# A change to a kernel

A Trainium2 kernel in raw Bass for eight cores. Each change is traced through the code before it is run; then its result is given, and at the end why.

## The inputs

The reference program's inputs, by name, type and shape, before any split over the cores:

~~~text
x: float32 [8, 128, 256]
ctx_2048: float32 [8, 128, 256]
mask_1xSxS2_ff0: float32 [1, 128, 128]
L0_xattn_Wq: float32 [256, 2048]
L0_xattn_bq: float32 [2048]
L0_xattn_Wk: float32 [256, 512]
L0_xattn_bk: float32 [512]
L0_xattn_Wv: float32 [256, 512]
L0_xattn_bv: float32 [512]
L0_xattn_Wo: float32 [2048, 256]
L0_xattn_qn_w: float32 [128]
L0_xattn_kn_w: float32 [128]
L0_ffn_gate_weight: float32 [32, 256]
L0_ffn_gate_up_proj: float32 [32, 192, 256]
L0_ffn_down_proj: float32 [32, 256, 96]
L1_xattn_wq: float32 [256, 256]
L1_xattn_bq: float32 [256]
L1_xattn_wkv: float32 [512, 256]
L1_xattn_bkv: float32 [512]
L1_xattn_wp: float32 [256, 256]
L1_xattn_bp: float32 [256]
L1_ffn_gate_w: float32 [1024, 256]
L1_ffn_gate_b: float32 [1024]
L1_ffn_val_w: float32 [1024, 256]
L1_ffn_val_b: float32 [1024]
L1_ffn_out_w: float32 [256, 1024]
L1_ffn_out_b: float32 [256]
~~~

## The kernel

This version passes the check below. Parts that the changes do not touch are left out, as marked.

~~~python
from contextlib import ExitStack
import concourse.bass as bass
from concourse import mybir
P = 128
BANK = 512
F32 = mybir.dt.float32
F32R = mybir.dt.float32r
BF16 = mybir.dt.bfloat16
ALU = mybir.AluOpType
ACT = mybir.ActivationFunctionType
AX_X = mybir.AxisListType.X
CORES = 8
B, S, D = 8, 128, 256
KC = D // P
NH0, NKV0, HD0 = 16, 4, 128
GH = NH0 // NKV0
NE, TOPK, INTER = 32, 8, 96
THRESHOLD = 0.8
EG = 4
NG = NE // EG
GW = EG * INTER
GT = GW // P
NH1 = 16
HD1 = D // NH1
HC = P // HD1
HB = 4
VW = HD1 + 1
LAST1 = D - HB * HD1
HIDDEN = 4 * D
HALF = HIDDEN // 2
QUARTER = HIDDEN // 4
POOLS = 208
QUADRANT = 32
HP = QUADRANT // HD1
HT = HIDDEN // P
RND = 12582912.0
LN_EPS, RMS_EPS = 1e-5, 1e-6
WGU = 2 * KC * GW
WDN = GT * D
WM = WGU + WDN
LEAD = 4
SPLIT_DOWN = (1, 3, 4, 5, 6)
WHOLE_DOWN = tuple(g for g in range(NG) if g not in SPLIT_DOWN)
POOL_DOWN = 5
VECTOR_DOWN = tuple(g for g in SPLIT_DOWN if g != POOL_DOWN)
WARM_START, WARM_KEYS, WARM_QUERY, WARM_MAXIMA, WARM_NORM, WARM_PROBS, WARM_LAST, WARM_OUT, WARM_HIDDEN = 11, 1, 12, 6, 15, 2, 1, 6, 15
BQ0, BV0, QN, KN, BQ1, BK1 = (slice(a, a + n) for a, n in ((0, NH0), (16, NKV0), (20, 1), (21, 1), (22, KC), (24, KC)))
COLS = 26
BV1, BP, BG, BVAL, BO = (slice(a, a + n) for a, n in (
    (0, D), (D, D), (2 * D, HIDDEN), (2 * D + HIDDEN, HIDDEN), (2 * D + 2 * HIDDEN, D)))
ROWS = 3 * D + 2 * HIDDEN
K_MADE, K_SQ, K_SUMS, K_NORM, K_SCALED, K_TURNED, K_KEPT = range(1, 8)
SIGNALS = """
x_in ctx_in cols_in mask_in bk_in wk_in wv_in gate_in wkv1_in wqp_in bias1_in wf_in0 wf_in1 wf_in2 out_stored
ident ones bk_zeroed head_mask powers key_scale
vpe1 rstd1 xn1 x1_turned x1_kept vpe2 rstd2 xn2 x2_turned x2_kept vpe3 rstd3 vpe4 rstd4
keys0 v_made v_kept
q_made q_kept q_sq ssq q_eps q_norm scores scores_read maxima exps sums_inverted probs p_turned p_kept pv o_kept y0 x1_added
logits r_max ex comb x_hi x_lo wgu_hi wgu_lo0 wgu_lo1 wdn_hi wdn_lo wdn_lo_pool
gate_up silu gu weighed h_turned h_hi h_split h_kept down
k1_made k1_kept v1_made v1_kept v1_ready pair_mask keys1
wqp_scale wqp_ready wqp_turned wqp_kept wp_split units_zeroed
wsum gamma_made gamma_ready wf_raw wf_clipped wf_ready
x3_scale x3_ready x3_turned x3_kept q1_made q1_kept0 q1_kept1 s1 s1_max s1_exp p1_turned p1_kept0 p1_kept1
pv1 o1_made o1_by_127 o_ready o_turned o1_kept out1 x2_biased x3_added
x4_ready x4_turned x4_kept mm_gate mm_val gate_b_split val_biased gate_silu
h_inv h_ready0 h_ready1 hid_pool hid_dve hid_by_127 hid_turned hid_kept0 hid_kept1 ffn_out x3_biased done
chain
""".split()
def build(nc, io, out):
    with ExitStack() as ctx:
        room = ctx
        def sb(name, shape, dt=F32):
            return room.enter_context(nc.sbuf_tensor(name, shape, dt))
        psum = ctx.enter_context(nc.psum_tensor("psum", [P, 8 * BANK], F32))
        bank = [psum[:, i * BANK:(i + 1) * BANK] for i in range(8)]
        s = {n: ctx.enter_context(nc.semaphore(n)) for n in SIGNALS}
        wq_in = [ctx.enter_context(nc.semaphore(f"wq_in{g}")) for g in range(NKV0)]
        wo_in = [ctx.enter_context(nc.semaphore(f"wo_in{g}")) for g in range(NKV0)]
        wm_in = [ctx.enter_context(nc.semaphore(f"wm_in{g}")) for g in range(NG)]
        x = sb("x", [P, D])
        ctx_t = sb("ctx_t", [P, KC, S])
        cols = sb("cols", [P, COLS])
        mask = sb("mask", [P, S])
        gate_t = sb("gate_t", [P, KC, NE])
        wkv1 = sb("wkv1", [P, KC, 2 * D])
        wqp = sb("wqp", [P, 2 * KC, D])
        wm = sb("wm", [P, NG, WM])
        wf = sb("wf", [P, 3, KC * HIDDEN])
        bias1 = sb("bias1", [P, ROWS])
        ident = sb("ident", [P, P])
        ones = sb("ones", [P, P])
        pos_half = sb("pos_half", [P, 1])
        neg_half = sb("neg_half", [P, 4])
        head_mask = sb("head_mask", [P, HC])
        key_scale = sb("key_scale", [P, 1])
        pair_mask = sb("pair_mask", [P, HP])
        seen = sb("seen", [P, 2])
        wsum = sb("wsum", [P, 3])
        w_amax = sb("w_amax", [P, 2 * KC])
        w_scale = sb("w_scale", [P, 2 * KC])
        w_inv = sb("w_inv", [P, 2 * KC])
# ... lines 103 to 173 left out
        silu = sb("silu", [P, 2, GW])
        gu = sb("gu", [P, 3, GW])
        h0 = sb("h0", [P, 2, GW])
        h0_t = sb("h0_t", [P, 2, GW])
# ... lines 178 to 214 left out
        SA, SB, TURN, QA, QB, PT, OT, ACC = 0, 7, 2, 4, 5, 6, 3, 1
# ... lines 216 to 221 left out
        H_BANK = (0, 4, 5, 3)
        turned_quarter = lambda i: by_head(bank[H_BANK[i]][:, 0:QUARTER], QUARTER // P)
        turned_place = lambda i: hid_t[:, i * HT // 4:(i + 1) * HT // 4, :]
        LATE = 6
        block = ctx.enter_context(nc.Block())
        def wait_kept(engine, g):
            if g in SPLIT_DOWN:
                engine.wait_ge(s["h_split"], SPLIT_DOWN.index(g) + 1)
            else:
                engine.wait_ge(s["h_kept"], WHOLE_DOWN.index(g) + 1)
        def turned_bank(g):
            return bank[0] if g >= LEAD and g % 2 == 0 else bank[TURN]
        def down_place(g):
            if g < LEAD:
                return wdh[:, :], wdl[:, :]
            i, half = divmod(g - LEAD, 2)
            at = slice(half * WDN, (half + 1) * WDN)
            return wgh[:, i, at], wgl[:, i, at]
# ... lines 240 to 243 left out
        def _(sp):
# ... lines 245 to 258 left out
            for j in range(3):
                sp.dma_start(wf[:, j, :], io[("gate_w", "val_w", "out_w")[j]]).then_inc(s[f"wf_in{j}"], 16)
            for g in range(NG):
                sp.dma_start(wm[:, g, :], io["wm"][g]).then_inc(wm_in[g], 16)
            sp.dma_start(bias1[:, :], io["bias1"].partition_broadcast(P)).then_inc(s["bias1_in"], 16)
# ... lines 264 to 267 left out
        def _(pe):
            def turn(to, src, n, signal):
                for c in range(n):
                    last = nc.tensor.transpose(to[:, c * P:(c + 1) * P], src[:, c * P:(c + 1) * P], ident[:, :])
                last.then_inc(s[signal], 1)
            def keep_clock(n, to):
                for _ in range(n):
                    nc.tensor.matmul(to[:, 0:P], ones[:, :], ones[:, :], start=True, stop=True)
# ... lines 276 to 299 left out
            def values():
                pe.wait_ge(s["wv_in"], 16)
                for c in range(KC):
                    last = nc.tensor.matmul(bank[ACC], ctx_t[:, c, :], wkv0[:, 1, c, :], start=c == 0, stop=c == KC - 1)
                last.then_inc(s["v_made"], 1)
            def turn_keys():
                pe.wait_ge(s["keys0"], K_SCALED)
                turn(bank[PT], k_scaled, NKV0, "keys0")
            def sums_of_squares(g):
                pe.wait_ge(s["q_sq"], g + 1)
                if g >= 1:
                    pe.wait_ge(s["q_eps"], g)
                for r in range(GH):
                    h = g * GH + r
                    last = nc.tensor.matmul(bank[TURN][:, D + h:D + h + 1], q_sq[:, g % 2, r * S:(r + 1) * S], ones[:, 0:1],
                                            start=True, stop=True)
                last.then_inc(s["ssq"], 1)
# ... lines 317 to 326 left out
            def turn_probs(g):
                pe.wait_ge(s["probs"], g + 1)
                if g >= 1:
                    pe.wait_ge(s["p_kept"], g)
                turn(bank[PT], probn[:, g % 2], GH, "p_turned")
            def attend(g):
                pe.wait_ge(s["p_kept"], g + 1)
                if g == 0:
                    pe.wait_ge(s["v_kept"], 1)
                if g >= 1:
                    pe.wait_ge(s["o_kept"], g)
                nc.tensor.matmul(bank[OT], v[:, g * HD0:(g + 1) * HD0], p_t[:, g % 2], start=True, stop=True).then_inc(s["pv"], 1)
            def out_projection(g, first, end):
                pe.wait_ge(s["o_kept"], g + 1)
                pe.wait_ge(wo_in[g], 16)
                for r in range(first, end):
                    h = g * GH + r
                    last = nc.tensor.matmul(bank[ACC][:, 0:D], o_t[:, g % 2, r * S:(r + 1) * S], wo[:, h, :],
                                            start=h == 0, stop=h == NH0 - 1)
                if end == GH:
                    last.then_inc(s["y0"], 1)
            def keys1():
                pe.wait_ge(s["wkv1_in"], 16)
                pe.wait_ge(s["q_kept"], NKV0)
                for j in range(KC):
                    for c in range(KC):
                        last = nc.tensor.matmul(bank[QA][:, j * S:(j + 1) * S], wkv1[:, c, j * P:(j + 1) * P], ctx_t[:, c, :],
                                                start=c == 0, stop=c == KC - 1)
                last.then_inc(s["k1_made"], 1)
            def values1():
                for c in range(KC):
                    last = nc.tensor.matmul(bank[QB][:, 0:D], ctx_t[:, c, :], wkv1[:, c, D:2 * D], start=c == 0, stop=c == KC - 1)
                last.then_inc(s["v1_made"], 1)
# ... lines 360 to 388 left out
            def weight_sizes():
                pe.wait_ge(s["wsum"], 3)
                pe.wait_ge(s["scores_read"], NKV0)
                nc.tensor.matmul(bank[SB][:, 0:3], ones[:, :], wsum[:, :], start=True, stop=True).then_inc(s["gamma_made"], 1)
            pe.wait_ge(s["wqp_ready"], 1)
            pe.wait_ge(s["p_kept"], NKV0)
            for j in range(2):
                for r in range(KC):
                    for c in range(KC):
                        last = nc.tensor.transpose(bank[(SA, PT)[j]][:, c * D + r * P:c * D + (r + 1) * P],
                                                   wqp[:, j * KC + r, c * P:(c + 1) * P], ident[:, :])
                last.then_inc(s["wqp_turned"], 1)
            pe.wait_ge(s["xn2"], 1)
            pe.wait_ge(s["q_eps"], NKV0)
            turn(bank[TURN], xn, KC, "x2_turned")
            weight_sizes()
            pe.wait_ge(s["x1_added"], 1)
            nc.tensor.matmul(bank[ACC][:, 0:D], ident[:, :], x1[:, :], start=True, stop=False)
            pe.wait_ge(s["x2_kept"], 1)
            pe.wait_ge(s["gate_in"], 16)
            for c in range(KC):
                last = nc.tensor.matmul(bank[TURN][:, D:D + NE], xn_t[:, 1, c, :], gate_t[:, c, :], start=c == 0, stop=c == KC - 1)
            last.then_inc(s["logits"], 1)
            def gate_up(g):
                pe.wait_ge(wm_in[g], 16)
                if g == 0:
                    pe.wait_ge(s["o_kept"], NKV0)
                    pe.wait_ge(s["k1_kept"], 1)
                if g == 1:
                    pe.wait_ge(s["v1_kept"], 1)
                    pe.wait_ge(s["wqp_kept"], 2)
                if g == 2:
                    pe.wait_ge(s["gamma_ready"], 1)
                if g >= 3:
                    pe.wait_ge(s["gu"], g - 2)
                if g >= LEAD:
                    pe.wait_ge(s["x_lo"], 1)
                    pe.wait_ge(s["wgu_lo0"], g - LEAD + 1)
                    pe.wait_ge(s["wgu_lo1"], g - LEAD + 1)
                    for half in range(2):
                        for c in range(KC):
                            at = slice((half * KC + c) * GW, (half * KC + c + 1) * GW)
                            high, low = wgh[:, g % 2, at], wgl[:, g % 2, at]
                            to = gu_bank[g % 3][half][:, 0:GW]
                            nc.tensor.matmul(to, xh[:, c, :], high, start=c == 0, stop=False)
                            nc.tensor.matmul(to, xh[:, c, :], low, start=False, stop=False)
                            last = nc.tensor.matmul(to, xl[:, c, :], high, start=False, stop=c == KC - 1)
                    last.then_inc(s["gate_up"], 1)
                    return
                for half in range(2):
                    for c in range(KC):
                        at = (half * KC + c) * GW
                        last = nc.tensor.matmul(gu_bank[g % 3][half][:, 0:GW], xn_t[:, 1, c, :], wm[:, g, at:at + GW],
                                                start=c == 0, stop=c == KC - 1)
                last.then_inc(s["gate_up"], 1)
            def turn_hidden(g):
                pe.wait_ge(s["weighed"], g + 1)
                if g == 0:
                    pe.wait_ge(s["r_max"], 1)
                    pe.wait_ge(s["ex"], 1)
                if 1 <= g < LEAD:
                    wait_kept(pe, g - 1)
                if g > LEAD:
                    wait_kept(pe, g - 2)
                turn(turned_bank(g), h0[:, g % 2], GT, "h_turned")
            def down(g):
                wait_kept(pe, g)
                to = bank[ACC][:, 0:D]
                if g not in SPLIT_DOWN:
                    for t in range(GT):
                        at = WGU + t * D
                        last = nc.tensor.matmul(to, h0_t[:, g % 2, t * P:(t + 1) * P], wm[:, g, at:at + D],
                                                start=False, stop=g == NG - 1 and t == GT - 1)
                else:
                    if g == POOL_DOWN:
                        pe.wait_ge(s["wdn_lo_pool"], 1)
                    else:
                        pe.wait_ge(s["wdn_lo"], VECTOR_DOWN.index(g) + 1)
                    place = down_place(g)
                    for t in range(GT):
                        high, low = (w[:, t * D:(t + 1) * D] for w in place)
                        h_high, h_low = (h[:, g % 2, t * P:(t + 1) * P] for h in (hh, hl))
                        nc.tensor.matmul(to, h_high, high, start=False, stop=False)
                        nc.tensor.matmul(to, h_high, low, start=False, stop=False)
                        last = nc.tensor.matmul(to, h_low, high, start=False, stop=g == NG - 1 and t == GT - 1)
                last.then_inc(s["down"], 1)
            for g in range(LEAD):
                gate_up(g)
            for g in range(LEAD):
                turn_hidden(g)
                if g == LEAD - 1:
                    pe.wait_ge(s["gu"], LEAD + 2)
                    turn_hidden(LEAD)
                gate_up(g + LEAD)
                down(g)
            for g in range(LEAD, NG):
                if g + 1 < NG:
                    turn_hidden(g + 1)
                down(g)
            keep_clock(WARM_QUERY, bank[5])
            pe.wait_ge(s["x3_ready"], 1)
            turn(bank[TURN], x_dq, KC, "x3_turned")
            pe.wait_ge(s["x3_kept"], 1)
            pe.wait_ge(s["wqp_kept"], 2)
            for j in range(KC):
                for c in range(KC):
                    last = nc.tensor.matmul(q1_bank[j][:, 0:S], wqp_t[:, 0, c, j * P:(j + 1) * P], x3_t[:, c, :],
                                            start=c == 0, stop=c == KC - 1)
                last.then_inc(s["q1_made"], 1)
            def scores1(c):
                pe.wait_ge(s[f"q1_kept{c}"], 1)
                pe.wait_ge(s["keys1"], c + 1)
                for j in range(4):
                    rows = slice(j * QUADRANT, (j + 1) * QUADRANT)
                    last = nc.tensor.matmul(s1_bank[j][:, c * HP * S:(c + 1) * HP * S], q1_t[rows, c, :], kd[rows, c, :, :],
                                            start=True, stop=True)
                    if c == KC - 1:
                        last.then_inc(s["s1"], 1)
            def turn_probs1(j):
                pe.wait_ge(s["s1_exp"], j + 1)
                if j >= 2:
                    pe.wait_ge(s[f"p1_kept{j % 2}"], j // 2)
                for r in range(HB):
                    last = nc.tensor.transpose(p1_bank[j % 2][:, r * S:(r + 1) * S], prob1[:, j * HB + r, :], ident[:, :])
                last.then_inc(s["p1_turned"], 1)
            def attend1(j):
                pe.wait_ge(s[f"p1_kept{j % 2}"], j // 2 + 1)
                if j == 0:
                    pe.wait_ge(s["v1_ready"], 1)
                    pe.wait_ge(s["x2_biased"], 1)
                for r in range(HB):
                    h = j * HB + r
                    to = bank[ACC][:, h * VW:(h + 1) * VW] if j < 3 else bank[LATE][:, r * VW:(r + 1) * VW]
                    last = nc.tensor.matmul(to, p1_t[:, j, r * S:(r + 1) * S],
                                            v1b[:, h, :], start=True, stop=True)
                last.then_inc(s["pv1"], 1)
            for c in range(KC):
                scores1(c)
            keep_clock(WARM_MAXIMA, bank[TURN])
            turn_probs1(0)
            keep_clock(WARM_PROBS, bank[TURN])
            turn_probs1(1)
            attend1(0)
            turn_probs1(2)
            attend1(1)
            turn_probs1(3)
            attend1(2)
            keep_clock(WARM_LAST, bank[TURN])
            attend1(3)
            keep_clock(WARM_OUT, bank[5])
            pe.wait_ge(s["o_ready"], 1)
            turn(bank[TURN], whole, KC, "o_turned")
            pe.wait_ge(s["o1_kept"], 1)
            pe.wait_ge(s["wp_split"], 2)
            for part in (wp_hi, wp_lo):
                for c in range(KC):
# ... lines 545 to 579 left out
        def _(dve):
            steps = [0]
            def chained(ins):
                steps[0] += 1
                ins.then_inc(s["chain"], 1)
                dve.wait_ge(s["chain"], steps[0])
            def moments(n, src):
                i = n - 1
                chained(nc.vector.bn_stats(stats[:, i, :], src))
                chained(nc.vector.bn_aggr(mv[:, i, :], stats[:, i, :]))
            def variance(n):
                i = n - 1
                nc.vector.tensor_scalar(vpe[:, i:i + 1], mv[:, i, 1:2], LN_EPS, None, ALU.add).then_inc(s[f"vpe{n}"], 1)
            def normed(n, src):
                i = n - 1
                dve.wait_ge(s[f"rstd{n}"], 1)
                return nc.vector.tensor_scalar(xn[:, :], src[:, :], mv[:, i, 0:1], rstd[:, i:i + 1], ALU.subtract, ALU.mult)
# ... lines 597 to 624 left out
            def key_sums():
                dve.wait_ge(s["keys0"], K_SQ)
                chained(nc.vector.tensor_reduce(k_sum[:, 0, :], by_head(k_sq[:, :], NKV0), AX_X, ALU.add))
                nc.vector.tensor_scalar(k_sum[:, 1, :], k_sum[:, 0, :], HD0 * RMS_EPS, None, ALU.add).then_inc(s["keys0"], 1)
            def scale_keys():
                dve.wait_ge(s["keys0"], K_NORM)
                nc.vector.tensor_tensor(by_head(k_scaled[:, :], NKV0), by_head(bank[SA], NKV0), spread(k_norm[:, :], HD0),
                                        ALU.mult).then_inc(s["keys0"], 1)
            def keep_queries(g):
                dve.wait_ge(s["q_made"], g + 1)
                nc.vector.tensor_tensor(by_head(q_t[:, g, :], GH), by_head(q_bank[g % 2], GH),
                                        spread(cols[:, g * GH:(g + 1) * GH], S), ALU.add).then_inc(s["q_kept"], 1)
            def query_sums(g):
                dve.wait_ge(s["ssq"], g + 1)
                nc.vector.tensor_scalar(q_eps[:, heads(g)], bank[TURN][:, D + g * GH:D + (g + 1) * GH], HD0 * RMS_EPS, None,
                                        ALU.add).then_inc(s["q_eps"], 1)
# ... lines 641 to 652 left out
            def largest_scores(g):
                dve.wait_ge(s["scores_read"], g + 1)
                nc.vector.tensor_reduce(nmax[:, heads(g)], by_head(sc[:, g % 2], GH), AX_X, ALU.max, negate=True
                                        ).then_inc(s["maxima"], 1)
            def invert_sums(g):
                dve.wait_ge(s["exps"], g + 1)
                nc.vector.reciprocal(rinv[:, heads(g)], rsum[:, heads(g)]).then_inc(s["sums_inverted"], 1)
            def scales_of_wqp():
                dve.wait_ge(s["wqp_in"], 16)
                for j in range(2):
                    last = nc.vector.tensor_reduce(w_amax[:, j * KC:(j + 1) * KC], wqp[:, j * KC:(j + 1) * KC, :], AX_X, ALU.max,
                                                   apply_absolute_value=True)
                chained(last)
                chained(nc.vector.tensor_scalar(w_scale[:, :], w_amax[:, :], 1.0 / 127.0, 1e-8, ALU.mult, ALU.max))
                nc.vector.reciprocal(w_inv[:, :], w_scale[:, :]).then_inc(s["wqp_scale"], 1)
            def dequantised_wqp():
                dve.wait_ge(s["wqp_scale"], 1)
                for r in range(2 * KC):
                    last = nc.vector.tensor_scalar(wqp[:, r, :], wqp[:, r, :], w_inv[:, r:r + 1], RND, ALU.mult, ALU.add)
                chained(last)
                for r in range(2 * KC):
                    last = nc.vector.tensor_scalar(wqp[:, r, :], wqp[:, r, :], RND, w_scale[:, r:r + 1], ALU.subtract, ALU.mult)
                last.then_inc(s["wqp_ready"], 1)
            def keep_out(g):
                dve.wait_ge(s["pv"], g + 1)
                if g >= 2:
                    dve.wait_ge(s["y0"], g - 1)
                nc.vector.tensor_scalar(o_t[:, g % 2], bank[OT], cols[:, BV0][:, g:g + 1], None, ALU.add).then_inc(s["o_kept"], 1)
# ... lines 681 to 714 left out
            def gammas():
                dve.wait_ge(s["gamma_made"], 1)
                chained(nc.vector.tensor_scalar(gamma[:, :], bank[SB][:, 0:3], 1.0 / (D * HIDDEN), 1e-5, ALU.mult, ALU.max))
                nc.vector.reciprocal(ginv[:, :], gamma[:, :]).then_inc(s["gamma_ready"], 1)
            def low_x():
                dve.wait_ge(s["x_hi"], 1)
                nc.vector.tensor_tensor(xl[:, :, :], xn_t[:, 1], xh[:, :, :].bitcast(F32), ALU.subtract).then_inc(s["x_lo"], 1)
            gammas()
            nc.vector.memset(r_prob[:, NE:], -1.0)
            dve.wait_ge(s["logits"], 1)
            dve.wait_ge(s["rstd2"], 1)
            chained(nc.vector.tensor_reduce(r_max[:, :], bank[TURN][:, D:D + NE], AX_X, ALU.max, negate=True))
            nc.vector.tensor_tensor(r_max[:, :], r_max[:, :], rstd[:, 1:2], ALU.mult).then_inc(s["r_max"], 1)
            dve.wait_ge(s["ex"], 1)
            chained(nc.vector.reciprocal(r_inv[:, :], r_sum[:, :]))
            chained(nc.vector.tensor_scalar(r_prob[:, 0:NE], r_ex[:, :], r_inv[:, 0:1], None, ALU.mult))
            chained(nc.vector.max(top[:, :], r_prob[:, 0:NE]))
            chained(nc.vector.tensor_reduce(tsum[:, 0:1], top[:, :], AX_X, ALU.add))
            chained(nc.vector.tensor_scalar(tsum[:, 0:1], tsum[:, 0:1], 1e-12, None, ALU.max))
            chained(nc.vector.reciprocal(tinv[:, 0:1], tsum[:, 0:1]))
            chained(nc.vector.tensor_scalar(share[:, :], top[:, :], tinv[:, 0:1], None, ALU.mult))
            chained(nc.vector.tensor_tensor_scan(cum[:, :], share[:, :], share[:, :], 0.0, ALU.add, ALU.bypass))
            nc.vector.tensor_copy(kept[:, 0:1], top[:, 0:1])
            nc.vector.tensor_copy(find[:, 0:1], top[:, 0:1])
            nc.vector.tensor_scalar(left[:, 1:], cum[:, 0:TOPK - 1], THRESHOLD, 1.0, ALU.is_lt, ALU.subtract)
            chained(nc.vector.scalar_tensor_tensor(kept[:, 1:], cum[:, 0:TOPK - 1], THRESHOLD, top[:, 1:], ALU.is_lt, ALU.mult))
            nc.vector.tensor_tensor(find[:, 1:], kept[:, 1:], left[:, 1:], ALU.add)
            chained(nc.vector.tensor_reduce(tsum[:, 1:2], kept[:, :], AX_X, ALU.add))
            chained(nc.vector.tensor_scalar(tsum[:, 1:2], tsum[:, 1:2], 1e-12, None, ALU.max))
            chained(nc.vector.reciprocal(tinv[:, 1:2], tsum[:, 1:2]))
            nc.vector.tensor_tensor(tinv[:, 1:2], tinv[:, 1:2], rstd[:, 1:2], ALU.mult)
            chained(nc.vector.match_replace(rest[:, :], find[:, :], r_prob[:, :], -2.0))
            chained(nc.vector.tensor_tensor(sel[:, :], rest[:, 0:NE], r_prob[:, 0:NE], ALU.not_equal))
            nc.vector.scalar_tensor_tensor(comb[:, :], sel[:, :], tinv[:, 1:2], r_prob[:, 0:NE], ALU.mult, ALU.mult
                                           ).then_inc(s["comb"], 1)
            def gate_times_up(g):
                dve.wait_ge(s["silu"], g + 1)
                if g >= 3:
                    dve.wait_ge(s["weighed"], g - 2)
                nc.vector.tensor_tensor(gu[:, g % 3, :], silu[:, g % 2, :], gu_bank[g % 3][1][:, 0:GW], ALU.mult).then_inc(s["gu"], 1)
            def clipped_wf(j):
                dve.wait_ge(s["wf_raw"], j + 1)
                nc.vector.tensor_scalar(wf[:, j, :], wf[:, j, :], RND + 1.0, RND - 1.0, ALU.min, ALU.max).then_inc(s["wf_clipped"], 1)
            def ternary_wf(j):
                dve.wait_ge(s["wf_clipped"], j + 1)
                nc.vector.tensor_scalar(w_ffn[:, j, :], wf[:, j, :], RND, None, ALU.subtract).then_inc(s["wf_ready"], 1)
            def low_gate_up(g):
                dve.wait_ge(s["wgu_hi"], 2 * (g - LEAD) + 2)
                at = slice(WGU // 2, WGU)
                nc.vector.tensor_tensor(wgl[:, g % 2, at], wm[:, g, at], wgh[:, g % 2, at].bitcast(F32), ALU.subtract
                                        ).then_inc(s["wgu_lo1"], 1)
            def low_down(g):
                dve.wait_ge(s["wdn_hi"], SPLIT_DOWN.index(g) + 1)
                high, low = down_place(g)
                nc.vector.tensor_tensor(low, wm[:, g, WGU:], high.bitcast(F32), ALU.subtract).then_inc(s["wdn_lo"], 1)
            def low_hidden(g):
                dve.wait_ge(s["h_hi"], SPLIT_DOWN.index(g) + 1)
                nc.vector.tensor_tensor(hl[:, g % 2, :], turned_bank(g)[:, 0:GW], hh[:, g % 2, :].bitcast(F32), ALU.subtract
                                        ).then_inc(s["h_split"], 1)
            gate_times_up(0)
            low_x()
            clipped_wf(0)
            gate_times_up(1)
            ternary_wf(0)
            low_gate_up(LEAD)
            gate_times_up(2)
            low_gate_up(LEAD + 1)
            gate_times_up(3)
            low_down(1)
            gate_times_up(4)
            low_hidden(1)
            low_gate_up(LEAD + 2)
            clipped_wf(1)
            gate_times_up(5)
            low_gate_up(LEAD + 3)
            gate_times_up(6)
            low_down(3)
            low_hidden(3)
            low_hidden(4)
            low_down(4)
            gate_times_up(7)
            low_hidden(5)
            low_down(6)
            low_hidden(6)
            ternary_wf(1)
            dve.wait_ge(s["down"], NG)
            x2 = bank[ACC][:, 0:D]
            chained(normed_and_quantised(3, x2, 0, 1e-8))
            dve.wait_ge(s["x3_scale"], 1)
            nc.vector.tensor_scalar(x_dq[:, :], whole[:, :], RND, scale[:, 0:1], ALU.subtract, ALU.mult).then_inc(s["x3_ready"], 1)
            nc.vector.tensor_tensor(x2b[:, :], x2, bias1[:, BP], ALU.add).then_inc(s["x2_biased"], 1)
            clipped_wf(2)
            dve.wait_ge(s["q1_made"], 2)
            nc.vector.tensor_scalar(q1_t[:, 1, :], q1_bank[1][:, 0:S], cols[:, BQ1][:, 1:2], None, ALU.add).then_inc(s["q1_kept1"], 1)
            def largest1(j):
                dve.wait_ge(s["s1"], j + 1)
                nc.vector.tensor_reduce(nmax1[:, j * HB:(j + 1) * HB], by_head(s1_bank[j], HB), AX_X, ALU.max, negate=True
                                        ).then_inc(s["s1_max"], 1)
            def keep_probs1(j):
                dve.wait_ge(s["p1_turned"], j + 1)
                nc.vector.tensor_copy(p1_t[:, j, :], p1_bank[j % 2]).then_inc(s[f"p1_kept{j % 2}"], 1)
            def weighted_values(h, n, sums):
                part = sums[:, 0:n * VW].rearrange("p (h d) -> p h d", h=n)
                chained(nc.vector.reciprocal(rinv1[:, h:h + n], part[:, :, HD1]))
                nc.vector.tensor_tensor(by_head(o1[:, h * HD1:(h + n) * HD1], n), part[:, :, 0:HD1], spread(rinv1[:, h:h + n], HD1),
                                        ALU.mult).then_inc(s["o1_made"], 1)
            largest1(0)
            largest1(1)
            largest1(2)
            keep_probs1(0)
            largest1(3)
            keep_probs1(1)
            chained(nc.vector.memset(o1[:, D + 1:], 127.0 * 1e-8))
            keep_probs1(3)
            dve.wait_ge(s["pv1"], 3)
            weighted_values(0, NH1 - HB, bank[ACC])
            dve.wait_ge(s["o1_made"], 1)
            chained(nc.vector.tensor_reduce(o1[:, D:D + 1], o1[:, 0:LAST1], AX_X, ALU.max, apply_absolute_value=True))
            dve.wait_ge(s["pv1"], 4)
            weighted_values(NH1 - HB, HB, bank[LATE])
            dve.wait_ge(s["o1_made"], 2)
            chained(nc.vector.tensor_reduce(amax[:, 1:2], o1[:, LAST1:], AX_X, ALU.max, apply_absolute_value=True))
            chained(nc.vector.reciprocal(inv[:, 1:2], amax[:, 1:2]))
            dve.wait_ge(s["o1_by_127"], 2)
            nc.vector.tensor_scalar(whole[:, :], o1_127[:, :], inv[:, 1:2], RND, ALU.mult, ALU.add).then_inc(s["o_ready"], 1)
            scaled = nc.vector.tensor_scalar(scale[:, 1:2], amax[:, 1:2], 1.0 / 127.0, None, ALU.mult)
            ternary_wf(2)
            chained(scaled)
            dve.wait_ge(s["out1"], 1)
            nc.vector.scalar_tensor_tensor(x3[:, :], bank[0][:, 0:D], scale[:, 1:2], x2b[:, :], ALU.mult, ALU.add
                                           ).then_inc(s["x3_added"], 1)
            dve.wait_ge(s["x3_added"], 1)
            normed_and_quantised(4, x3[:, :], 2, 1e-5 / 127.0).then_inc(s["x4_ready"], 1)
            dve.wait_ge(s["rstd4"], 2)
            for j in range(2):
                last = nc.vector.scalar_tensor_tensor(unit[:, j:j + 1], amax[:, 2:3], rstd[:, 3:4], gamma[:, j:j + 1], ALU.mult, ALU.mult)
            chained(last)
            chained(nc.vector.reciprocal(inv_unit[:, :], unit[:, 0:1]))
            dve.wait_ge(s["units_zeroed"], 1)
            chained(nc.vector.tensor_copy(unit_hi[:, :], inv_unit[:, :]))
# ... lines 855 to 864 left out
            def hidden(half):
                dve.wait_ge(s["gate_silu"], half + 1)
                dve.wait_ge(s["val_biased"], half + 1)
                at = slice(half * HALF + POOLS, (half + 1) * HALF)
                nc.vector.tensor_tensor(hid[:, at], gate_s[:, at], val[:, at], ALU.mult).then_inc(s["hid_dve"], 1)
# ... lines 870 to 892 left out
        def _(act):
# ... lines 894 to 898 left out
            def keep_x(n):
                act.wait_ge(s[f"x{n}_turned"], 1)
                nc.scalar.activation(xn_t[:, n - 1], by_head(bank[TURN][:, 0:D], KC), ACT.Copy).then_inc(s[f"x{n}_kept"], 1)
            def keep_keys():
                act.wait_ge(s["keys0"], K_TURNED)
                act.wait_ge(s["key_scale"], 1)
                nc.scalar.activation(k_t[:, :], bank[PT], ACT.Copy, scale=key_scale[:, 0:1]).then_inc(s["keys0"], 1)
            def squares(g):
                act.wait_ge(s["q_kept"], g + 1)
                if g >= 2:
                    act.wait_ge(s["ssq"], g - 1)
                nc.scalar.activation(q_sq[:, g % 2], q_t[:, g], ACT.Square).then_inc(s["q_sq"], 1)
            def exps(g):
                act.wait_ge(s["maxima"], g + 1)
                if g >= 2:
                    act.wait_ge(s["probs"], g - 1)
                for r in range(GH):
                    h = g * GH + r
                    last = nc.scalar.activation(prob[:, g % 2, r * S:(r + 1) * S], sc[:, g % 2, r * S:(r + 1) * S], ACT.Exp,
                                                bias=nmax[:, h:h + 1], accum_out=rsum[:, h:h + 1])
                last.then_inc(s["exps"], 1)
            def keep_probs(g):
                act.wait_ge(s["p_turned"], g + 1)
                if g >= 2:
                    act.wait_ge(s["pv"], g - 1)
                nc.scalar.activation(p_t[:, g % 2], bank[PT], ACT.Copy).then_inc(s["p_kept"], 1)
            def keep_out(g):
                act.wait_ge(s["pv"], g + 1)
                if g >= 2:
                    act.wait_ge(s["y0"], g - 1)
                nc.scalar.activation(o_t[:, g % 2], bank[OT], ACT.Identity, bias=cols[:, BV0][:, g:g + 1]).then_inc(s["o_kept"], 1)
# ... lines 930 to 947 left out
            keep_probs(2)
            keep_probs(3)
            def sizes(j):
                act.wait_ge(s[f"wf_in{j}"], 16)
                act.wait_ge(s["q_made"], NKV0)
                if j == 2:
                    act.wait_ge(s["wsum"], 1)
                own = wq[:, j % 2 * KC:(j % 2 + 1) * KC]
                nc.scalar.activation(own, wf[:, j, :].rearrange("p (g c n) -> p g c n", g=KC, c=KC), ACT.Abs,
                                     accum_out=wsum[:, j:j + 1]).then_inc(s["wsum"], 1)
            act.wait_ge(s["k1_made"], 1)
            for c in range(KC):
                last = nc.scalar.activation(k1_t[:, c, :], bank[QA][:, c * S:(c + 1) * S], ACT.Identity, bias=cols[:, BK1][:, c:c + 1])
            last.then_inc(s["k1_kept"], 1)
            for j in range(3):
                sizes(j)
            act.wait_ge(s["v1_made"], 1)
            nc.scalar.activation(v1[:, :], bank[QB][:, 0:D], ACT.Copy).then_inc(s["v1_kept"], 1)
            keep_x(2)
            act.wait_ge(s["x2_kept"], 1)
            nc.scalar.activation(xh[:, :, :], xn_t[:, 1], ACT.Copy).then_inc(s["x_hi"], 1)
            for j in range(2):
                act.wait_ge(s["wqp_turned"], j + 1)
                nc.scalar.activation(wqp_t[:, j], by_head(bank[(SA, PT)[j]], KC), ACT.Copy).then_inc(s["wqp_kept"], 1)
            act.wait_ge(s["r_max"], 1)
            nc.scalar.activation(r_ex[:, :], bank[TURN][:, D:D + NE], ACT.Exp, bias=r_max[:, 0:1], scale=rstd[:, 1:2], accum_out=r_sum[:, 0:1]
                                 ).then_inc(s["ex"], 1)
            def silus(g):
                act.wait_ge(s["gate_up"], g + 1)
                if g >= 2:
                    act.wait_ge(s["gu"], g - 1)
                nc.scalar.activation(silu[:, g % 2, :], gu_bank[g % 3][0][:, 0:GW], ACT.Silu, scale=rstd[:, 1:2]).then_inc(s["silu"], 1)
            def keep_hidden(g):
                act.wait_ge(s["h_turned"], g + 1)
                if g >= 2:
                    act.wait_ge(s["down"], g - 1)
                if g not in SPLIT_DOWN:
                    nc.scalar.activation(h0_t[:, g % 2, :], turned_bank(g)[:, 0:GW], ACT.Copy).then_inc(s["h_kept"], 1)
                else:
                    nc.scalar.activation(hh[:, g % 2, :], turned_bank(g)[:, 0:GW], ACT.Copy).then_inc(s["h_hi"], 1)
            def high_gate_up(g, half):
                act.wait_ge(wm_in[g], 16)
                if g >= LEAD + 2:
                    act.wait_ge(s["gate_up"], g - 1)
                at = slice(half * WGU // 2, (half + 1) * WGU // 2)
                nc.scalar.activation(wgh[:, g % 2, at], wm[:, g, at], ACT.Copy).then_inc(s["wgu_hi"], 1)
            def high_down(g):
                act.wait_ge(wm_in[g], 16)
                if g == SPLIT_DOWN[1]:
                    act.wait_ge(s["down"], SPLIT_DOWN[0] + 1)
                if g >= LEAD:
                    act.wait_ge(s["gate_up"], LEAD + 3 + (g - LEAD) // 2)
                nc.scalar.activation(down_place(g)[0], wm[:, g, WGU:], ACT.Copy).then_inc(s["wdn_hi"], 1)
            def raw_wf(j):
                act.wait_ge(s["gamma_ready"], 1)
                nc.scalar.activation(wf[:, j, :], wf[:, j, :], ACT.Copy, bias=RND, scale=ginv[:, j:j + 1]).then_inc(s["wf_raw"], 1)
            raw_wf(0)
            silus(0)
            raw_wf(1)
            silus(1)
            high_gate_up(LEAD, 0)
            high_gate_up(LEAD, 1)
            silus(2)
            high_gate_up(LEAD + 1, 0)
            high_gate_up(LEAD + 1, 1)
            keep_hidden(0)
            silus(3)
            high_down(1)
            silus(4)
            high_gate_up(LEAD + 2, 0)
            high_gate_up(LEAD + 2, 1)
            keep_hidden(1)
            silus(5)
            keep_hidden(2)
            high_gate_up(LEAD + 3, 0)
            high_gate_up(LEAD + 3, 1)
            silus(6)
            high_down(3)
            keep_hidden(3)
            keep_hidden(4)
            high_down(4)
            high_down(5)
            silus(7)
            keep_hidden(5)
            high_down(6)
            keep_hidden(6)
            keep_hidden(7)
            raw_wf(2)
            nc.scalar.activation(seen[:, 0:1], ident[:, 0:1], ACT.Exp)
            act.wait_ge(s["down"], NG)
            act.wait_ge(s["bias1_in"], 16)
            nc.scalar.activation(gate_b[:, :], bias1[0:3 * QUADRANT, BG], ACT.Copy).then_inc(s["gate_b_split"], 1)
            nc.scalar.activation(wp_hi[:, :, :], wqp_t[:, 1], ACT.Copy).then_inc(s["wp_split"], 1)
            act.wait_ge(s["x3_turned"], 1)
            nc.scalar.activation(x3_t[:, :, :], by_head(bank[TURN][:, 0:D], KC), ACT.Copy).then_inc(s["x3_kept"], 1)
            act.wait_ge(s["q1_made"], 1)
            nc.scalar.activation(q1_t[:, 0, :], q1_bank[0][:, 0:S], ACT.Identity, bias=cols[:, BQ1][:, 0:1]).then_inc(s["q1_kept0"], 1)
            def exps1(j):
                act.wait_ge(s["s1_max"], j + 1)
                for r in range(HB):
                    h = j * HB + r
                    last = nc.scalar.activation(prob1[:, h, :], s1_bank[j][:, r * S:(r + 1) * S], ACT.Exp, bias=nmax1[:, h:h + 1])
                last.then_inc(s["s1_exp"], 1)
            for j in range(4):
                exps1(j)
            act.wait_ge(s["p1_turned"], 3)
            nc.scalar.activation(p1_t[:, 2, :], p1_bank[0], ACT.Copy).then_inc(s["p1_kept0"], 1)
            for n, at in ((1, slice(0, LAST1)), (2, slice(LAST1, D))):
                act.wait_ge(s["o1_made"], n)
                nc.scalar.activation(o1_127[:, at], o1[:, at], ACT.Copy, scale=127.0).then_inc(s["o1_by_127"], 1)
            act.wait_ge(s["o_turned"], 1)
            nc.scalar.activation(o1_t[:, :, :], by_head(bank[TURN][:, 0:D], KC), ACT.Copy, bias=-RND).then_inc(s["o1_kept"], 1)
            nc.scalar.activation(seen[:, 1:2], ident[:, 0:1], ACT.Silu)
            act.wait_ge(s["x4_turned"], 1)
            nc.scalar.activation(x4_t[:, :, :], by_head(bank[TURN][:, 0:D], KC), ACT.Copy, bias=-RND).then_inc(s["x4_kept"], 1)
            act.wait_ge(s["x4_turned"], 2)
            nc.scalar.activation(units_t[:, :], bank[TURN][0:3 * QUADRANT, 0:P], ACT.Copy).then_inc(s["x4_kept"], 1)
            for half in range(2):
                act.wait_ge(s["mm_gate"], half + 1)
                nc.scalar.activation(gate_s[:, half * HALF:(half + 1) * HALF], s1_bank[half], ACT.Silu, scale=unit[:, 0:1]
                                     ).then_inc(s["gate_silu"], 1)
            for half in range(2):
                at = slice(half * HALF, (half + 1) * HALF)
                act.wait_ge(s["hid_dve"], half + 1)
                act.wait_ge(s["hid_pool"], half + 1)
                nc.scalar.activation(hid_127[:, at], hid[:, at], ACT.Copy, scale=127.0).then_inc(s["hid_by_127"], 1)
            act.wait_ge(s["h_inv"], 1)
            act.wait_ge(s["hid_by_127"], 2)
            nc.scalar.activation(hid_rnd[:, 3 * QUARTER:], hid_127[:, 3 * QUARTER:], ACT.Copy, bias=RND, scale=inv[:, 3:4]
                                 ).then_inc(s["h_ready1"], 1)
            for i, quarter in ((0, 0), (2, 1)):
                act.wait_ge(s["hid_turned"], i + 1)
                nc.scalar.activation(turned_place(quarter), turned_quarter(quarter), ACT.Copy, bias=-RND).then_inc(s["hid_kept1"], 1)
        @block.gpsimd
        def _(pool):
            nc.gpsimd.memset(ident[:, :], 0.0).then_inc(s["ident"], 1)
            nc.gpsimd.memset(pos_half[:, :], 0.5).then_inc(s["powers"], 1)
            nc.gpsimd.memset(neg_half[:, :], -0.5).then_inc(s["powers"], 1)
            pool.wait_ge(s["ident"], 1)
            nc.gpsimd.affine_select(out=ident[:, :], in_=ident[:, :], compare_op=ALU.not_equal, fill=1.0,
                                    base=0, pattern=[[-1, P]], channel_multiplier=1).then_inc(s["ident"], 1)
            def inverse_std(n, count=1):
                i = n - 1
                pool.wait_ge(s[f"vpe{n}"], count)
                nc.gpsimd.tensor_tensor(rstd[:, i:i + 1], vpe[:, i:i + 1], neg_half[:, 0:1], ALU.pow).then_inc(s[f"rstd{n}"], 1)
            pool.wait_ge(s["powers"], 2)
            inverse_std(1)
            nc.gpsimd.memset(head_mask[:, :], float(HD1) ** -0.5).then_inc(s["head_mask"], 1)
            pool.wait_ge(s["head_mask"], 1)
            nc.gpsimd.affine_select(out=head_mask[:, :], in_=head_mask[:, :], compare_op=ALU.is_ge, fill=0.0,
                                    base=0, pattern=[[-HD1, HC]], channel_multiplier=1).then_inc(s["head_mask"], 1)
            pool.wait_ge(s["head_mask"], 2)
            nc.gpsimd.affine_select(out=head_mask[:, :], in_=head_mask[:, :], compare_op=ALU.is_ge, fill=0.0,
                                    base=HD1 - 1, pattern=[[HD1, HC]], channel_multiplier=-1).then_inc(s["head_mask"], 1)
            def query_norms(g):
                pool.wait_ge(s["q_eps"], g + 1)
                nc.gpsimd.tensor_tensor(q_norm[:, heads(g)], q_eps[:, heads(g)], neg_half[:, :], ALU.pow).then_inc(s["q_norm"], 1)
            def normed_probs(g):
                pool.wait_ge(s["sums_inverted"], g + 1)
                if g >= 2:
                    pool.wait_ge(s["p_turned"], g - 1)
                nc.gpsimd.tensor_tensor(by_head(probn[:, g % 2], GH), by_head(prob[:, g % 2], GH), spread(rinv[:, heads(g)], S),
                                        ALU.mult).then_inc(s["probs"], 1)
            pool.wait_ge(s["keys0"], K_SUMS)
            nc.gpsimd.tensor_tensor(k_norm[:, :], k_sum[:, 1, :], neg_half[:, :], ALU.pow).then_inc(s["keys0"], 1)
            query_norms(0)
            query_norms(1)
            query_norms(2)
            normed_probs(0)
            query_norms(3)
            normed_probs(1)
            normed_probs(2)
            normed_probs(3)
            def spread_keys(c):
                keys = k1_t[:, c, :].rearrange("p (o e) -> p o e", o=1).broadcast_to([P, HP, S])
                nc.gpsimd.tensor_tensor(kd[:, c], keys, spread(pair_mask[:, :], S), ALU.mult).then_inc(s["keys1"], 1)
            pool.wait_ge(s["pair_mask"], 1)
            pool.wait_ge(s["k1_kept"], 1)
            for c in range(KC):
                spread_keys(c)
            inverse_std(2)
            def weigh(g):
                pool.wait_ge(s["gu"], g + 1)
                if g == 0:
                    pool.wait_ge(s["comb"], 1)
                if g >= 2:
                    pool.wait_ge(s["h_turned"], g - 1)
                nc.gpsimd.tensor_tensor(by_head(h0[:, g % 2, :], EG), by_head(gu[:, g % 3, :], EG),
                                        spread(comb[:, g * EG:(g + 1) * EG], INTER), ALU.mult).then_inc(s["weighed"], 1)
            def low_gate_up(g):
                pool.wait_ge(s["wgu_hi"], 2 * (g - LEAD) + 1)
                at = slice(0, WGU // 2)
                nc.gpsimd.tensor_tensor(wgl[:, g % 2, at], wm[:, g, at], wgh[:, g % 2, at].bitcast(F32), ALU.subtract
                                        ).then_inc(s["wgu_lo0"], 1)
            def low_down(g):
                pool.wait_ge(s["wdn_hi"], SPLIT_DOWN.index(g) + 1)
                high, low = down_place(g)
                nc.gpsimd.tensor_tensor(low, wm[:, g, WGU:], high.bitcast(F32), ALU.subtract).then_inc(s["wdn_lo_pool"], 1)
            weigh(0)
            nc.gpsimd.memset(v1b[:, :, HD1:VW], 1.0)
            weigh(1)
            low_gate_up(LEAD)
            low_gate_up(LEAD + 1)
            weigh(2)
            low_gate_up(LEAD + 2)
            weigh(3)
            weigh(4)
            low_gate_up(LEAD + 3)
            weigh(5)
            weigh(6)
            low_down(POOL_DOWN)
            weigh(7)
            nc.gpsimd.memset(units[:, :], 0.0).then_inc(s["units_zeroed"], 1)
            pool.wait_ge(s["bias1_in"], 16)
            pool.wait_ge(s["v1_kept"], 1)
            nc.gpsimd.tensor_tensor(v1b[:, :, 0:HD1], by_head(v1[:, :], NH1), by_head(bias1[:, BV1], NH1), ALU.add).then_inc(s["v1_ready"], 1)
            def floor_and_inverse_std(n, i):
                pool.wait_ge(s[f"vpe{n}"], 1)
                nc.gpsimd.tensor_tensor(low[:, i:i + 1], low[:, i:i + 1], pos_half[:, :], ALU.pow).then_inc(s[f"rstd{n}"], 1)
                inverse_std(n, 2)
            floor_and_inverse_std(3, 0)
            pool.wait_ge(s["x3_ready"], 1)
            pool.wait_ge(s["wp_split"], 1)
            nc.gpsimd.tensor_tensor(wp_lo[:, :, :], wqp_t[:, 1], wp_hi[:, :, :].bitcast(F32), ALU.subtract).then_inc(s["wp_split"], 1)
            pool.wait_ge(s["wp_split"], 2)
            pool.wait_ge(s["gate_b_split"], 1)
            low_row = gate_b[QUADRANT:QUADRANT + 1, :]
            nc.gpsimd.tensor_tensor(low_row, bias1[QUADRANT:QUADRANT + 1, BG], low_row.bitcast(F32), ALU.subtract
                                    ).then_inc(s["gate_b_split"], 1)
            pool.wait_ge(s["gate_b_split"], 2)
            floor_and_inverse_std(4, 2)
            nc.gpsimd.tensor_tensor(x3b[:, :], x3[:, :], bias1[:, BO], ALU.add).then_inc(s["x3_biased"], 1)
            for half in range(2):
                pool.wait_ge(s["gate_silu"], half + 1)
                pool.wait_ge(s["val_biased"], half + 1)
                at = slice(half * HALF, half * HALF + POOLS)
                nc.gpsimd.tensor_tensor(hid[:, at], gate_s[:, at], val[:, at], ALU.mult).then_inc(s["hid_pool"], 1)
def lay_out(i):
    import numpy as np
    a = {n: np.asarray(w) for n, w in i.items()}
    def chunked(w):
        return w.reshape(-1, P, w.shape[1]).transpose(1, 0, 2)
    wq = chunked(a["L0_xattn_Wq"]).reshape(P, KC, NKV0, GH * HD0).transpose(2, 0, 1, 3)
    c, p = np.divmod(np.arange(D), P)
    own = (HB * (p // QUADRANT) + HP * c + p % QUADRANT // HD1) * HD1 + p % HD1
    wkv1 = np.concatenate([a["L1_xattn_wkv"][:D][own], a["L1_xattn_wkv"][D:]])
    cols = np.concatenate([
        a["L0_xattn_bq"].reshape(NH0, HD0).T, a["L0_xattn_bv"].reshape(NKV0, HD0).T,
        a["L0_xattn_qn_w"][:, None], a["L0_xattn_kn_w"][:, None],
        a["L1_xattn_bq"][own].reshape(KC, P).T, a["L1_xattn_bkv"][:D][own].reshape(KC, P).T], axis=1)
    gu = a["L0_ffn_gate_up_proj"]
    inner = [w.reshape(NG, GW, KC, P).transpose(0, 3, 2, 1).reshape(NG, P, KC * GW) for w in (gu[:, :INTER], gu[:, INTER:])]
    down = a["L0_ffn_down_proj"].transpose(0, 2, 1).reshape(NG, GT, P, D).transpose(0, 2, 1, 3).reshape(NG, P, GT * D)
    shared = {
        "wk0": chunked(a["L0_xattn_Wk"]), "wv0": chunked(a["L0_xattn_Wv"]), "wq": wq, "wo": chunked(a["L0_xattn_Wo"]),
        "bk": a["L0_xattn_bk"][None], "cols": cols, "mask": a["mask_1xSxS2_ff0"][0],
        "gate_t": chunked(a["L0_ffn_gate_weight"].T), "wm": np.concatenate([*inner, down], axis=2),
        "wkv1": chunked(wkv1.T),
        "wqp": np.concatenate([w.reshape(KC, P, D) for w in (a["L1_xattn_wq"][own], a["L1_xattn_wp"])]).transpose(1, 0, 2),
        "gate_w": chunked(a["L1_ffn_gate_w"].T).reshape(P, -1), "val_w": chunked(a["L1_ffn_val_w"].T).reshape(P, -1),
        "out_w": chunked(a["L1_ffn_out_w"].T).reshape(P, -1),
        "bias1": np.concatenate([a["L1_xattn_bkv"][D:], a["L1_xattn_bp"], a["L1_ffn_gate_b"], a["L1_ffn_val_b"], a["L1_ffn_out_b"]]),
    }
    shared = {f"in_{n}": np.ascontiguousarray(w) for n, w in shared.items()}
    return [{**shared, "in_x": np.ascontiguousarray(a["x"][b]), "in_ctx_t": np.ascontiguousarray(chunked(a["ctx_2048"][b].T))}
            for b in range(CORES)]
def kernel(**inputs):
    import numpy as np
    import concourse.bacc as bacc
    from concourse.bass_utils import run_bass_kernel_spmd
    nc = bacc.Bacc("TRN2", target_bir_lowering=False, num_devices=CORES)
    maps = lay_out(inputs)
    io = {n[3:]: nc.dram_tensor(n, w.shape, mybir.dt.from_np(w.dtype), kind="ExternalInput").ap() for n, w in maps[0].items()}
    out = nc.dram_tensor("out", (S, D), F32, kind="ExternalOutput").ap()
    build(nc, io, out)
    r = run_bass_kernel_spmd(nc, maps, core_ids=list(range(CORES)))
    return np.stack([r.results[b]["out"] for b in range(CORES)])
~~~

## The check

Each version is built for the chip and then run in the instruction-level simulator with its race detector on. The run must end, and the outputs must be finite and agree with the reference within bounds. A version can fail by a data race, a semaphore race, a deadlock, NaN or inf, wrong values, a read of memory that it has not written, or a refusal by the build. The simulator fills memory that was never written with NaN and refuses most reads of bytes that still belong to an earlier tile. The race detector takes semaphore waits and drains, with what follows from them, as order. Queue order serves between TensorE's matmuls and transposes, except in the row-tile case below; on another engine it does not order a compute instruction's write after an earlier compute instruction's read, whatever the distance. It also counts as data races, when nothing orders them, two engines on one PSUM bank and 32-partition quadrant, reads included; two matmuls from different row tiles of one tiling mode into one bank and quadrant; and two Pool instructions in which different Q7 cores both read or both write the same 16 partitions, the cores being counted from each operand's start partition. A wait on an engine's compute instruction covers its earlier compute instructions. Most reads of SBUF or PSUM bytes last written under another tensor's name are refused, padding included.

## Change 1, to the kernel above

~~~diff
--- before.py
+++ after.py
@@ -472,15 +472,14 @@
                         nc.tensor.matmul(to, h_high, low, start=False, stop=False)
                         last = nc.tensor.matmul(to, h_low, high, start=False, stop=g == NG - 1 and t == GT - 1)
                 last.then_inc(s["down"], 1)
-            for g in range(LEAD):
+            for g in range(LEAD - 1):
                 gate_up(g)
             for g in range(LEAD):
                 turn_hidden(g)
-                if g == LEAD - 1:
-                    pe.wait_ge(s["gu"], LEAD + 2)
-                    turn_hidden(LEAD)
-                gate_up(g + LEAD)
                 down(g)
+                gate_up(g + LEAD - 1)
+            gate_up(NG - 1)
+            turn_hidden(LEAD)
             for g in range(LEAD, NG):
                 if g + 1 < NG:
                     turn_hidden(g + 1)
~~~

### Trace

1. The hunks, in order.
 - `for g in range(LEAD - 1): gate_up(g)`: the TensorE prologue now issues gate_up 0, 1, 2 instead of 0 to 3. It touches `gu_bank[g % 3]` and semaphore `gate_up`.
 - In the LEAD loop, the `pe.wait_ge(s["gu"], LEAD + 2)` and early `turn_hidden(LEAD)` at g = 3 are removed.
 - `gate_up(g + LEAD)` before `down(g)` becomes `gate_up(g + LEAD - 1)` after it.
 - After the loop come `gate_up(NG - 1)` and `turn_hidden(LEAD)`. These touch bank 0, the h0 slots and `h_turned`.

2. New TensorE order, with LEAD = 4 and NG = 32 / 4 = 8: gu0, gu1, gu2, th0, down0, gu3, th1, down1, gu4, th2, down2, gu5, th3, down3, gu6, gu7, th4, then th5, down4 and so on. Each gate_up index from 0 to 7 is issued once and in ascending order, so the counts behind `gate_up` keep their meaning. Each turn_hidden is also issued once, in order.

3. Prologue. gu2 waits `gamma_ready` >= 1, which `gammas()` on VectorE supplies after `gamma_made`, issued earlier on TensorE by `weight_sizes()`. Nothing here depends on gu3.

4. Trip g = 0. th0 waits `weighed` >= 1, `r_max` and `ex`. `weigh(0)` needs `gu` >= 1, from `gate_times_up(0)`, which needs `silus(0)`, which needs `gate_up` >= 1. Does `down(0)` get its data before gu3? Group 0 is in WHOLE_DOWN = (0, 2, 7), so it waits `h_kept` >= 1, from `keep_hidden(0)`. ScalarE reaches that through raw_wf(0), silus(0), raw_wf(1), silus(1), high_gate_up(4) twice, silus(2), high_gate_up(5) twice. silus(2) needs `gate_up` >= 3 and `gu` >= 1; three gate_ups exist. The `if g >= LEAD + 2` wait does not apply to 4 or 5. `keep_hidden(0)` runs and down0 proceeds.

5. gu3 waits `gu` >= 1, already met, writes `gu_bank[0]`, and raises `gate_up` to 4. ScalarE's silus(3) waits `gate_up` >= 4 and `gu` >= 2; `gate_times_up(1)` on VectorE has run. Next high_down(1): g = 1 is neither `SPLIT_DOWN[1]` = 3 nor >= LEAD, so only `wm_in[1]` matters, and `wdn_hi` becomes 1.

6. Trip g = 1. th1 waits `weighed` >= 2 and `wait_kept(pe, 0)`, both satisfied, and raises `h_turned` to 2. Then TensorE enters `down(1)`. Group 1 is split, so `wait_kept` is `engine.wait_ge(s["h_split"], 1)`. The only increment printed is in `low_hidden`, whose first call is `low_hidden(1)`, and that waits `h_hi` >= 1. `h_hi` comes only from `keep_hidden` of a split group, first `keep_hidden(1)`.

7. Where does ScalarE stand? Its printed order is `silus(3)`, `high_down(1)`, `silus(4)`, `high_gate_up(LEAD + 2, 0)`, `high_gate_up(LEAD + 2, 1)`, `keep_hidden(1)`. `silus(4)` waits `gate_up` >= 5. So far gu0, gu1, gu2 and gu3 have incremented it: 4. The fifth increment is from gu4, which TensorE issues after `down(1)`.
 The ring: TensorE in down(1) waits `h_split` 1; VectorE's low_hidden(1) waits `h_hi` 1; ScalarE's keep_hidden(1) sits behind silus(4), which waits `gate_up` 5; gu4 sits behind down(1). VectorE is in fact already stopped one call earlier, at `gate_times_up(4)`, on `silu` >= 5.

8. Could anything else supply the missing count? `gate_up` is incremented only inside `gate_up(g)`, and `h_split` only in `low_hidden`; semaphore waits on an engine's stream hold what follows. In the former order gu4 came before down(0) and gu5 before down(1), so `gate_up` stood at 6 at this point. The cycle holds on every schedule.

9. Was an earlier race opened? `down(0)` adds to ACC, which no gate_up before it touches in a new order; TensorE queue order covers its own writes. gu3 rewrites `gu_bank[0]`: `gu` >= 1 means gate_times_up(0) has read the up bank, and that ran after `silu` >= 1, so silus(0) has read the gate bank. The TURN bank for th1 is held by `wait_kept(pe, 0)`. `wgh` writes for groups 4 and 5 use fresh slots. No earlier conflict appears.

10. Remaining places, beyond the stop. The removed `gu` >= 6 wait before th4 is covered at its new place: gu7 waits `gu` >= 5, and th4 waits `weighed` >= 5, so group 4 is weighed. th4 writes bank 0; whether `gu_bank` includes it cannot be seen in the printed lines, and this point is never reached.

11. Weighing: the left-out lines precede or follow this region and add no `gate_up` increment within the printed functions. The first and certain fault is the four-link cycle at down(1), so the forecast is that the run stops with TensorE, VectorE and ScalarE waiting for ever, and Pool stopping behind them at `weigh(4)`.

Verdict before the run: it deadlocks (chance of passing: 2 in 100).

### Result

The version deadlocked.

~~~text
DeadlockException: Deadlock detected!
simulate(): machine quiescent with 6 timeline(s) still parked — deadlock:
  Core 0: ACT waits for PE, PE waits for DVE, DVE waits for ACT.
  Core 0: ACT is stuck at I-1127 (EventSemaphore, just before kernel.py:978): gate_up (Sem168) is 4 and must be >= 5. PE I-361 (Matmult, kernel.py:435) would add 1, but comes 23 instructions after I-335, where PE is stuck; 3 more instructions would add to it.
  Core 0: PE is stuck at I-335 (EventSemaphore, just before kernel.py:471): h_split (Sem174) is 0 and must be >= 1. DVE I-853 (TensorTensor, kernel.py:771) would add 1, but comes 2 instructions after I-850, where DVE is stuck; 4 more instructions would add to it.
  Core 0: DVE is stuck at I-850 (EventSemaphore, just before kernel.py:753): silu (Sem169) is 4 and must be >= 5. ACT I-1128 (Activation, kernel.py:978) would add 1, but comes 1 instruction after I-1127, where ACT is stuck; 3 more instructions would add to it.
  Core 0: SP is stuck at I-81 (DMACopy, kernel.py:265): done (Sem237) is 0 and must be >= 1. DVE I-1013 (TensorScalarPtr, kernel.py:890) would add 1, but comes 97 instructions after I-850, where DVE is stuck.
  Core 0: PL is stuck at I-1300 (TensorTensor, kernel.py:1139): wgu_hi (Sem162) is 4 and must be >= 5. ACT I-1131 (Activation, kernel.py:992) would add 1, but comes 3 instructions after I-1127, where ACT is stuck; 3 more instructions would add to it.
~~~

## Why change 1 failed

Another version passed the same check. Against the failing version (the hunks that bear on the fault; one other is left out):

~~~diff
--- before.py
+++ after.py
@@ -39,6 +39,7 @@
 WDN = GT * D
 WM = WGU + WDN
 LEAD = 4
+AHEAD = 3
 SPLIT_DOWN = (1, 3, 4, 5, 6)
 WHOLE_DOWN = tuple(g for g in range(NG) if g not in SPLIT_DOWN)
 POOL_DOWN = 5
@@ -446,6 +447,8 @@
                 if g == 0:
                     pe.wait_ge(s["r_max"], 1)
                     pe.wait_ge(s["ex"], 1)
+                if g == LEAD:
+                    pe.wait_ge(s["gu"], LEAD + 2)
                 if 1 <= g < LEAD:
                     wait_kept(pe, g - 1)
                 if g > LEAD:
@@ -472,15 +475,15 @@
                         nc.tensor.matmul(to, h_high, low, start=False, stop=False)
                         last = nc.tensor.matmul(to, h_low, high, start=False, stop=g == NG - 1 and t == GT - 1)
                 last.then_inc(s["down"], 1)
-            for g in range(LEAD - 1):
+            for g in range(AHEAD):
                 gate_up(g)
-            for g in range(LEAD):
+            for g in range(NG - AHEAD):
                 turn_hidden(g)
+                gate_up(g + AHEAD)
+                if g == LEAD:
+                    turn_hidden(LEAD + 1)
                 down(g)
-                gate_up(g + LEAD - 1)
-            gate_up(NG - 1)
-            turn_hidden(LEAD)
-            for g in range(LEAD, NG):
+            for g in range(NG - AHEAD, NG):
                 if g + 1 < NG:
                     turn_hidden(g + 1)
                 down(g)
@@ -775,22 +778,22 @@
             clipped_wf(0)
             gate_times_up(1)
             ternary_wf(0)
+            gate_times_up(2)
+            low_down(1)
             low_gate_up(LEAD)
-            gate_times_up(2)
+            gate_times_up(3)
+            low_hidden(1)
             low_gate_up(LEAD + 1)
-            gate_times_up(3)
-            low_down(1)
             gate_times_up(4)
-            low_hidden(1)
+            clipped_wf(1)
             low_gate_up(LEAD + 2)
-            clipped_wf(1)
             gate_times_up(5)
+            low_down(3)
+            low_hidden(3)
             low_gate_up(LEAD + 3)
             gate_times_up(6)
-            low_down(3)
-            low_hidden(3)
+            low_down(4)
             low_hidden(4)
-            low_down(4)
             gate_times_up(7)
             low_hidden(5)
             low_down(6)
@@ -1004,27 +1007,27 @@
             silus(0)
             raw_wf(1)
             silus(1)
+            silus(2)
+            keep_hidden(0)
+            high_down(1)
             high_gate_up(LEAD, 0)
             high_gate_up(LEAD, 1)
-            silus(2)
+            silus(3)
+            keep_hidden(1)
             high_gate_up(LEAD + 1, 0)
             high_gate_up(LEAD + 1, 1)
-            keep_hidden(0)
-            silus(3)
-            high_down(1)
             silus(4)
+            keep_hidden(2)
             high_gate_up(LEAD + 2, 0)
             high_gate_up(LEAD + 2, 1)
-            keep_hidden(1)
             silus(5)
-            keep_hidden(2)
+            high_down(3)
+            keep_hidden(3)
             high_gate_up(LEAD + 3, 0)
             high_gate_up(LEAD + 3, 1)
             silus(6)
-            high_down(3)
-            keep_hidden(3)
+            high_down(4)
             keep_hidden(4)
-            high_down(4)
             high_down(5)
             silus(7)
             keep_hidden(5)
~~~

TensorE now issues `down(g)` before `gate_up(g + LEAD - 1)`. At `down(1)` only gate_ups 0 to 3 have been issued, so `gate_up` is 4. `down(1)` waits for `h_split` >= 1, which VectorE's `low_hidden(1)` would give, but that stands behind `gate_times_up(4)`, waiting for `silu` >= 5. The fifth `silu` is `silus(4)` on ScalarE, which waits for `gate_up` >= 5, and that count comes only after `down(1)` in the TensorE stream. `keep_hidden(1)`, which would give the `h_hi` that `low_hidden(1)` also needs, is behind `silus(4)` as well. This is the message's three-engine ring: 4 against 5, 0 against 1, 4 against 5. The rule is the code's: a wait holds everything later on its engine.

The passing kernel had issued gate_ups 4 and 5 before `down(1)`. The repair puts `gate_up(g + AHEAD)` before `down(g)`, so the count is 5 there. It also moves `keep_hidden(1)` ahead of `silus(4)`, and `low_hidden(1)` ahead of `gate_times_up(4)`. By the code the TensorE reorder alone breaks this ring (not run); either way it is a cure, not a silencing.

A chip would hang too: the wait counts are unsatisfiable, the first cause of a kernel hang that the Trainium skill names (not run).

The trace in hindsight. The forecast was right, and steps 6 to 8 decided it with the ring the message prints. Step 11 is false in "Pool stopping behind them at `weigh(4)`": Pool is stuck in `low_gate_up(LEAD + 2)`, which precedes `weigh(3)`, with `wgu_hi` 4 against 2 * 2 + 1 = 5. Step 10 is false in its ground for "is covered at its new place": its two waits guarantee `gu` 5, where the removed wait asked for 6. What would order it is `down(3)`, whose `h_split` >= 2 follows `gate_times_up(6)` on VectorE, so no race is shown at `turn_hidden(LEAD)`. But `down(2)` and `down(3)` would each close a further ring: `keep_hidden(2)` is behind `silus(5)`, which waits for `gate_up` 6 where only 5 are issued, and `keep_hidden(3)` is behind `silus(6)`, which waits for 7 where only 6 are. The trace did not name these. The passing version waits for `LEAD + 2` outright. Steps 9 and 10 touch the left-out `gu_bank`; the message says nothing about it, and the place of step 10 was never reached.

To carry over. When a producer matmul group is moved behind a consumer on the TensorE queue, count the semaphore at the consumer's wait and compare it with every wait that precedes the awaited increment on the other engines' queues.
